# Layer norm, latent attention, balanced expert routing and expert feed-forward

A Trainium2 kernel in raw Bass, and a series of changes to it. Each change is traced through the code, then its result is given.

`build` loads constants and then runs `layer_norm_stage`, `attention_stage` and `ffn_stage`, each made of one program per engine inside an `nc.Block()`, ordered by hand-counted semaphores. The layer-norm stage takes the sixteen sequences in groups of four: the DVE and Pool compute statistics, the DVE and ACT write the two halves of `zb`, and the PE produces router scores. The attention stage walks each sequence through eight head pairs, with float32 operands split into a rounded part and a remainder; the PE multiplies, ACT rounds and exponentiates, and the DVE and Pool form remainders, maxima and sums. Search rounds of the token routing run between the pairs, and Pool scatters the resulting `order`. The feed-forward stage gathers rows by that order, and several semaphores start with a count so that the first use of a buffer does not block.

## The inputs

The reference program's inputs, by name, type and shape:

~~~text
L0_attn_x: float32 [16, 512, 256]
L0_attn_w_down_q: float32 [128, 256]
L0_attn_w_down_kv: float32 [128, 256]
L0_attn_w_up_q: float32 [1024, 128]
L0_attn_w_up_k: float32 [1024, 128]
L0_attn_w_up_v: float32 [1024, 128]
L0_attn_w_out: float32 [256, 1024]
L0_attn_ln_scale: float32 [256]
L0_attn_ln_bias: float32 [256]
L0_ffn_centroids: float32 [8, 256]
L0_ffn_ln_g: float32 [256]
L0_ffn_ln_b: float32 [256]
L0_ffn_w1: float32 [8, 256, 1024]
L0_ffn_b1: float32 [8, 1024]
L0_ffn_w2: float32 [8, 1024, 256]
L0_ffn_b2: float32 [8, 256]
~~~

## The kernel

This version passes the check below. Parts that the changes do not touch are left out, as marked.

~~~python
from contextlib import ExitStack
import numpy as np
import concourse.bass as bass
from concourse import mybir
F32 = mybir.dt.float32
F32R = mybir.dt.float32r
I32 = mybir.dt.int32
ACT = mybir.ActivationFunctionType
ALU = mybir.AluOpType
AX = mybir.AxisListType
RADD = bass.bass_isa.ReduceOp.add
P = 128
S = 512
D = 256
KD = D // P
H = 16
DH = 64
L = 128
PAIRS = H // 2
TQ = S // P
E = 8
FF = 1024
NF = FF // P
EPS = 1e-5
SCALE = 1.0 / 8.0
BIG = -3.0e38
SHIFTS = [28, 25, 22, 19, 16, 13, 10, 7, 4, 1, 0]
CANDS = 7
MROWS = 2 * TQ
def layer_norm_stage(nc, t, B):
    sem = {}
    with ExitStack() as c:
        def sb(name, shape, dt=F32):
            return c.enter_context(nc.sbuf_tensor(name, shape, dt))
        for n in (*(f"{w}{k}" for w in ("x_loaded", "stored") for k in range(4)), "stats_ready", "aggr_ready", "rows_ready", "z_ready", "base_ready",
                  "zt_full", "norm_ready", "score_full", "score_copied", "tile_full", "tile_copied", "pool_step", "passed"):
            sem[n] = c.enter_context(nc.semaphore("ln_" + n))
        GB = min(4, B)
# ... lines 39 to 43 left out
        zb = sb("ln_zb", [P, GB, TQ, 2 * D])
        normT = sb("ln_normT", [P, 2, KD, S])
        scoreT = sb("ln_scoreT", [E, 2, S])
        ps_z = c.enter_context(nc.psum_tensor("ln_ps_z", [P, 2, KD, S], F32))
        ps_s = c.enter_context(nc.psum_tensor("ln_ps_s", [E, 2, S], F32))
        ps_t = c.enter_context(nc.psum_tensor("ln_ps_t", [P, 2, S], F32))
        block = c.enter_context(nc.Block())
        ROWS0, SLOT0 = GB, 2
        @block.sync
        def _(sp):
            with sp.Fori(0, B // GB) as i:
                for k in range(GB):
                    sp.wait_ge(sem["base_ready"], GB * i + k + 1)
                    sp.wait_ge(sem["z_ready"], GB * i + k + 1)
                    sp.dma_start(x[:, k], t["x"][GB * i + k].rearrange("(t p) d -> p t d", p=P)).then_inc(sem[f"x_loaded{k}"], 16)
                for k in range(GB):
                    sp.wait_ge(sem["z_ready"], GB * i + k + 1 + ROWS0)
                    sp.wait_ge(sem["base_ready"], GB * i + k + 1 + ROWS0)
                    sp.dma_start(t["rows_by_seq"][GB * i + k], zb[:, k]).then_inc(sem[f"stored{k}"], 16)
            for k in range(GB):
                sp.wait_ge(sem[f"stored{k}"], 16 * (B // GB) + 16)
        @block.vector
        def _(dve):
            with dve.Fori(0, B // GB) as i:
                for k in range(GB):
                    dve.wait_ge(sem[f"x_loaded{k}"], 16 * i + 16)
                    for q in range(TQ):
                        last = nc.vector.bn_stats(st[:, k, q], x[:, k, q])
                last.then_inc(sem["stats_ready"], 1)
                dve.wait_ge(sem["stats_ready"], i + 1)
                dve.sem_inc(sem["passed"], 1)
                for k in range(GB):
                    for q in range(TQ):
                        last = nc.vector.bn_aggr(mv[:, k, q], st[:, k, q])
                last.then_inc(sem["aggr_ready"], 1)
                dve.wait_ge(sem["rows_ready"], i + 1)
                for k in range(GB):
                    dve.wait_ge(sem[f"stored{k}"], 16 * i + 16)
                    for q in range(TQ):
                        last = nc.vector.tensor_scalar(zb[:, k, q, 0:D], x[:, k, q], mv[:, k, q, 0:1],
                                                       rows[:, 0, k, q:q + 1], ALU.subtract, ALU.mult)
                    last.then_inc(sem["z_ready"], 1)
                for k in range(GB + 1):
                    if k < GB:
                        dve.wait_ge(sem["score_full"], GB * i + k + 1 + SLOT0)
                        nc.vector.tensor_copy(scoreT[:, k % 2], ps_s[:, k % 2]).then_inc(sem["score_copied"], 1)
                    if k:
                        j = k - 1
                        dve.wait_ge(sem["tile_full"], GB * i + j + 1)
                        nc.vector.tensor_copy(
                            t["scores"][:, :, bass.ds((GB * i + j) * TQ, TQ)],
                            ps_t[:, j % 2, 0:TQ * E].rearrange("p (t e) -> p e t", e=E)).then_inc(sem["tile_copied"], 1)
        @block.gpsimd
        def _(pool):
            nc.gpsimd.memset(tmp[:, 7], -0.5).then_inc(sem["pool_step"], 1)
            pool.sem_inc(sem["base_ready"], ROWS0)
            pool.sem_inc(sem["z_ready"], ROWS0)
            for k in range(GB):
                pool.sem_inc(sem[f"stored{k}"], 16)
            with pool.Fori(0, B // GB) as i:
                pool.wait_ge(sem["aggr_ready"], i + 1)
                mean = mv[:, :, :, 0]
                var = mv[:, :, :, 1]
                steps = [
                    lambda: nc.gpsimd.tensor_scalar(tmp[:, 0], var, EPS, None, ALU.add),
                    lambda: nc.gpsimd.tensor_tensor(tmp[:, 1], tmp[:, 0], tmp[:, 7], ALU.pow),
                    lambda: nc.gpsimd.tensor_tensor(tmp[:, 2], var, tmp[:, 1], ALU.mult),
                    lambda: nc.gpsimd.tensor_tensor(tmp[:, 3], tmp[:, 2], tmp[:, 1], ALU.mult),
                    lambda: nc.gpsimd.tensor_scalar(tmp[:, 4], tmp[:, 3], EPS, None, ALU.add),
                    lambda: nc.gpsimd.tensor_tensor(tmp[:, 5], tmp[:, 4], tmp[:, 7], ALU.pow),
                    lambda: nc.gpsimd.tensor_tensor(rows[:, 0], tmp[:, 5], tmp[:, 1], ALU.mult),
                    lambda: nc.gpsimd.tensor_scalar(rows[:, 1], tmp[:, 1], 2.0, 1.0, ALU.mult, ALU.add),
                    lambda: nc.gpsimd.tensor_tensor(tmp[:, 6], mean, tmp[:, 1], ALU.mult),
                ]
                for j, step in enumerate(steps):
                    pool.wait_ge(sem["pool_step"], 9 * i + j + 1)
                    pool.sem_inc(sem["passed"], 1)
                    step().then_inc(sem["pool_step"], 1)
                pool.wait_ge(sem["pool_step"], 9 * i + 10)
                pool.sem_inc(sem["passed"], 1)
                nc.gpsimd.tensor_scalar(rows[:, 2], tmp[:, 6], -2.0, None, ALU.mult).then_inc(sem["rows_ready"], 1)
        @block.scalar
        def _(act):
            with act.Fori(0, B // GB) as i:
                act.wait_ge(sem["rows_ready"], i + 1)
                for j in range(GB + 1):
                    if j < GB:
                        act.wait_ge(sem[f"stored{j}"], 16 * i + 16)
                        for q in range(TQ):
                            last = nc.scalar.activation(zb[:, j, q, D:2 * D], x[:, j, q], ACT.Identity,
                                                        bias=rows[:, 2, j, q:q + 1], scale=rows[:, 1, j, q:q + 1])
                        last.then_inc(sem["base_ready"], 1)
                    if j:
                        k = j - 1
                        act.wait_ge(sem["zt_full"], GB * i + k + 1)
                        act.wait_ge(sem["score_full"], GB * i + k + 1)
                        for kd in range(KD):
                            last = nc.scalar.activation(normT[:, k % 2, kd], ps_z[:, k % 2, kd], ACT.Identity,
                                                        bias=t["ffn_b"][:, kd:kd + 1], scale=t["ffn_g"][:, kd:kd + 1])
                        last.then_inc(sem["norm_ready"], 1)
        @block.tensor
        def _(pe):
            for name in ("norm_ready", "score_copied", "tile_copied", "score_full"):
                pe.sem_inc(sem[name], SLOT0)
            with pe.Fori(0, B // GB) as i:
                for j in range(GB + 2):
                    if j < GB:
                        n = GB * i + j
                        pe.wait_ge(sem["z_ready"], n + 1 + ROWS0)
                        pe.wait_ge(sem["norm_ready"], n + 1)
                        for kd in range(KD):
                            for q in range(TQ):
                                last = nc.tensor.transpose(ps_z[:, j % 2, kd, q * P:(q + 1) * P],
                                                           zb[:, j, q, kd * P:(kd + 1) * P], t["ident"][:])
                        last.then_inc(sem["zt_full"], 1)
                    if 0 <= j - 1 < GB:
                        k = j - 1
                        n = GB * i + k
                        pe.wait_ge(sem["norm_ready"], n + 1 + SLOT0)
                        pe.wait_ge(sem["score_copied"], n + 1)
                        for kd in range(KD):
# ... lines 165 to 167 left out
                    if 0 <= j - 2 < GB:
                        k = j - 2
                        n = GB * i + k
                        pe.wait_ge(sem["score_copied"], n + 1 + SLOT0)
                        pe.wait_ge(sem["tile_copied"], n + 1)
                        pe.sem_inc(sem["passed"], 1)
# ... lines 174 to 177 left out
def attention_stage(nc, t, a, B):
    R = F32R
    NT = B * S // P
    C = B * S // E
    assert B == 2 * E
    with ExitStack() as c:
        def sb(name, shape, dt=F32):
            return c.enter_context(nc.sbuf_tensor("at_" + name, shape, dt))
        def sem(name):
            return c.enter_context(nc.semaphore("at_" + name))
        wq = sb("wq", [P, 2, 2, H * DH], R)
        wk = sb("wk", [P, 2, 2, H * DH], R)
        wv = sb("wv", [P, 2, H * DH], R)
        wd = sb("wd", [P, 2, KD, 2, L], R)
        wo = sb("wo", [P, PAIRS, D])
        cos = sb("cos", [P, S])
        sin = sb("sin", [P, S])
        own = sb("own", [MROWS, MROWS])
        gb = sb("gb", [P, 2, KD])
        with ExitStack() as w:
            raw = {n: w.enter_context(nc.sbuf_tensor("at_raw_" + n, s, F32)) for n, s in
                   (("wq", [P, 2, H * DH]), ("wk", [P, 2, H * DH]), ("wv", [P, H * DH]), ("wd", [P, KD, 2, L]))}
            got = w.enter_context(nc.semaphore("at_weights_loaded"))
            rounded = w.enter_context(nc.semaphore("at_weights_rounded"))
            split = w.enter_context(nc.semaphore("at_weights_split"))
            block = w.enter_context(nc.Block())
            loads = [
                (raw["wq"][:], a["wq"]), (raw["wk"][:], a["wk"]), (raw["wv"][:], a["wv"]),
                (raw["wd"][:, :, 0], a["wdqT"].rearrange("(k p) l -> p k l", p=P)),
                (raw["wd"][:, :, 1], a["wdkvT"].rearrange("(k p) l -> p k l", p=P)),
                (wo[:], a["woT"].rearrange("(h p) d -> p h d", p=P)),
                (cos[:], a["cos"]), (sin[:], a["sin"]), (own[:], a["own_tile"]),
                (gb[:, 0], a["attn_g"]), (gb[:, 1], a["attn_b"]),
            ]
            @block.sync
            def _(sp):
                for dst, src in loads:
                    sp.dma_start(dst, src).then_inc(got, 16)
                sp.wait_ge(got, 16 * len(loads))
            @block.vector
            def _(dve):
                dve.wait_ge(got, 16 * len(loads))
                for n, (name, dst) in enumerate((("wq", wq), ("wk", wk), ("wv", wv), ("wd", wd))):
                    nc.vector.tensor_copy(dst[:, 0], raw[name][:]).then_inc(rounded, 1)
                    dve.wait_ge(rounded, n + 1)
                    nc.vector.tensor_tensor(dst[:, 1], raw[name][:], dst[:, 0].bitcast(F32), ALU.subtract).then_inc(split, 1)
        zr = sb("zr", [P, TQ, D])
        h32 = sb("h32", [P, 2, S])
        hs = sb("hs", [P, 2, KD, S], R)
        cl = sb("cl", [P, 2, 2, S], R)
        V = sb("V", [P, TQ, H * DH])
        rot = sb("rot", [P, 4, S])
# ... lines 230 to 257 left out
        ring = [c.enter_context(nc.psum_tensor(f"at_ring{i}", [P, 2, S], F32)) for i in range(2)]
        mb = c.enter_context(nc.psum_tensor("at_maxima", [P, 2, S], F32))
        po = c.enter_context(nc.psum_tensor("at_out", [P, S], F32))
        xb = c.enter_context(nc.psum_tensor("at_mixed", [P, S], F32))
# ... lines 262 to 279 left out
        PER_SEQ = TQ + PAIRS * TQ + 2
# ... lines 281 to 298 left out
        LIST_AT = {("odd", 0): 4, ("odd", 1): 5, ("even_last", 1): 0}
        KINDS = ("even", "odd", "even_last", "odd_last")
        X = {kind: {u: n for n, u in enumerate(x_order(kind))} for kind in KINDS}
        X_EVEN, X_ODD, X_EVEN_LAST = [len(X[kind]) for kind in KINDS[:3]]
# ... lines 303 to 305 left out
        def x_at(xs, use):
            return xs[0] + X[xs[1]][use]
        ROUNDS = len(SHIFTS)
        SUMS = ROUNDS + 2
        assert SUMS - 1 == PAIRS + LIST_AT["odd", 0]
        def each_pair(engine, body):
            with engine.Fori(0, E - 1) as i:
                body(i, 0, False)
                body(i, 1, False)
            body(E - 1, 0, True)
            body(E - 1, 1, True)
        WHAT = {"qA": (wq, 0, 0), "qB": (wq, 1, 0), "kA": (wk, 0, 1), "kB": (wk, 1, 1)}
        block = c.enter_context(nc.Block())
        @block.sync
        def _(sp):
            def load_z(b):
                sp.dma_start(zr[:], t["rows_by_seq"][b][:, :, 0:D]).then_inc(z_loaded, 16)
            def body(i, odd, last_two):
                b, last = 2 * i + odd, last_two and odd == 1
                if not last:
                    sp.wait_ge(res_stored, 16 * b + STORED0)
                    sp.sem_inc(reload, 1)
                    load_z(b + 1)
                    sp.wait_ge(ring_full, ring_at(b, "z") + 1)
                else:
                    sp.wait_ge(res_stored, 16 * b + STORED0)
                sp.sem_inc(reload, 1)
                sp.dma_start(zr[:], t["rows_by_seq"][b][:, :, D:2 * D]).then_inc(res_loaded, 16)
                sp.wait_ge(out_done, b + 1 + OUT0)
                sp.dma_start(t["rows_by_seq"][b][:, :, D:2 * D], zr[:]).then_inc(res_stored, 16)
            load_z(0)
            sp.wait_ge(ring_full, 1)
            sp.sem_inc(res_stored, STORED0)
            each_pair(sp, body)
            sp.wait_ge(res_stored, 16 * B + STORED0)
        @block.tensor
        def _(pe):
            T = nc.tensor
# ... lines 344 to 374 left out
            def project(n, what, p, seq):
# ... lines 376 to 382 left out
                mm3(xb[:], [w[:, i, swap, cols] for i in range(2)], [cl[:, i, which] for i in range(2)],
                    True, True).then_inc(x_full, 1)
            def maxima(g, p, j, b=None):
                par, head = p % 2, j // 2
# ... lines 387 to 390 left out
                if j == 0 and p == 1:
                    pe.wait_ge(out_done, b + OUT0)
                if j % 2 == 0:
                    pe.wait_ge(alo_ready, 2 * g + head + 1)
                for i in range(2):
                    q = 2 * (j % 2) + i
                    last = T.matmul(mb[:, i], qC[:, par, head, q * P:(q + 1) * P], kA[:, par, head], start=True, stop=True)
                last.then_inc(m_full, 1)
            def maxima_rows(g):
                pe.wait_ge(m_read, 4 * g + 4)
                T.transpose(mb[0:MROWS, 0, 0:P], mx[:], t["ident"][:]).then_inc(mt_full, 1)
            def scores(b, g, p, kt):
                par = p % 2
                n = ring_at(b, "S", p, kt)
                slot = ring_slot(n, ring_local(b, "S", p, kt))
                if kt == 0:
                    pe.wait_ge(m_rows, g + 1)
                    pe.wait_ge(qlo_ready, 2 * g + 2)
                    pe.wait_ge(kb_ready, g + 1)
                keys = slice(kt * P, (kt + 1) * P)
# ... lines 411 to 414 left out
                last.then_inc(ring_full, 1)
            def times_v(b, g, p, kt):
                if kt == 0:
                    pe.wait_ge(o_done, g + O0)
                pe.wait_ge(ring_read, ring_at(b, "S", p, kt) + 1)
                for head in range(2):
# ... lines 421 to 423 left out
                if kt == TQ - 1:
                    last.then_inc(pv_full, 1)
            def denominators(xs, g, p):
                pe.wait_ge(x_read, x_at(xs, ("den", p)))
                pe.wait_ge(summed, 3 * g + 3 + SUM0)
                for head in range(2):
                    last = T.matmul(xb[head * DH:(head + 1) * DH], t["ones"][:, 0:DH], psum_k[:, head], start=True, stop=True)
                last.then_inc(x_full, 1)
            def earlier(xs, e, j):
                pe.wait_ge(x_read, x_at(xs, ("list", j)))
                pe.wait_ge(rt_list, 2 * e + (1 if xs[1] == "even_last" else j + 1))
                T.matmul(xb[:, 0:NT], t["before"][:], w[:, 8 + j], start=True, stop=True)
                T.matmul(xb[:, NT:2 * NT], t["ones"][:], w[:, 8 + j], start=True, stop=True).then_inc(x_full, 1)
            def out_pair(b, p):
                pe.wait_ge(o_done, PAIRS * b + p + 1 + O0)
                for q in range(TQ):
                    last = T.matmul(mb[:, q // 2, (q % 2) * D:(q % 2 + 1) * D], oT[:, p, q * P:(q + 1) * P], wo[:, p],
                                    start=(p == 0 and q % 2 == 0), stop=(p == PAIRS - 1), skip_group_check=True)
                if p == PAIRS - 1:
                    last.then_inc(out_full, 1)
            def body(i, odd, last_two):
                b, last = 2 * i + odd, last_two and odd == 1
                xs = x_uses(i, odd, last_two)
                values(b)
                for p in range(PAIRS):
# ... lines 449 to 452 left out
                    def proj(what):
                        if ahead:
                            project(x_at(xs, (what, p + 2)), what, p + 2, b + (p + 2) // PAIRS)
                    def mxs(j):
                        if nxt:
                            maxima(g + 1, p + 1, j, b)
# ... lines 459 to 466 left out
                    proj("qA")
                    if p:
                        times_v(*prev, 2)
                    mxs(1)
                    proj("qB")
                    scores(b, g, p, 2)
                    mxs(2)
                    proj("kA")
                    if p:
                        times_v(*prev, 3)
                    mxs(3)
                    scores(b, g, p, 3)
                    proj("kB")
                    if nxt:
                        maxima_rows(g + 1)
                    if p == 4 and not last:
# ... lines 483 to 508 left out
        def _(act):
            A = nc.scalar
# ... lines 511 to 524 left out
            def latent(b, n, last_use):
# ... lines 526 to 531 left out
                A.copy(cl[:, 0], h32[:]).then_inc(chi_ready, 1)
            def rounded(g, p, head, ring_done):
                par, s = p % 2, slice(head * DH, (head + 1) * DH)
                o = slice((1 - head) * DH, (2 - head) * DH)
# ... lines 536 to 541 left out
                if head == 0:
                    act.wait_ge(kr_ready, g + 1)
                A.copy(kA[s, par, head], kr[s]).then_inc(hi_ready, 1)
            def rounded_k(p):
                par = p % 2
# ... lines 547 to 549 left out
            def exps(b, g, p, kt):
                n = ring_at(b, "S", p, kt)
                act.wait_ge(ring_full, n + 1)
                if kt == 0:
                    act.wait_ge(pv_full, g - 1 + PV0)
                    act.wait_ge(summed, 3 * g - 3 + SUM0)
                A.activation(probs[:, p % 2, kt], ring[ring_local(b, "S", p, kt) % 2][:], ACT.Exp, scale=SCALE).then_inc(ring_read, 1)
            def body(i, odd, last_two):
                b, last = 2 * i + odd, last_two and odd == 1
                xs = x_uses(i, odd, last_two)
                for kt in range(TQ):
                    n = ring_at(b, "V", 0, kt)
                    act.wait_ge(ring_full, n + 1)
                    if kt == 0:
                        act.wait_ge(pv_full, PAIRS * b + PV0)
                    A.copy(V[:, kt].rearrange("p (n s) -> p n s", n=2), ring[kt % 2][:]).then_inc(ring_read, 1)
                for p in range(PAIRS):
                    g = PAIRS * b + p
                    nxt = not last or p + 1 < PAIRS
                    done = ring_at(b, "V") if p == 0 else ring_at(b, "S", p - 1, TQ - 1) + 1
                    if nxt:
                        rounded(g + 1, p + 1, 0, done)
                    exps(b, g, p, 0)
                    if nxt:
                        rounded(g + 1, p + 1, 1, None)
                    exps(b, g, p, 1)
                    if nxt:
                        rounded_k(p + 1)
                    exps(b, g, p, 2)
                    exps(b, g, p, 3)
                    if p == 4 and not last:
                        normed(b + 1, ring_at(b, "z"))
                    if p == 5 and not last:
                        latent(b + 1, ring_at(b, "c"), x_at(xs, ("kB", PAIRS - 1)) + 1)
# ... lines 584 to 591 left out
        def _(dve):
            V_ = nc.vector
            steps, first_step = [0], [0]
            neg, K, thr = one[:, 0:1], one[:, 1:2], cur[:, 0:1]
            def link(ins):
                ins.then_inc(rt_step, 1)
                steps[0] += 1
                dve.wait_ge(rt_step, first_step[0] + steps[0])
# ... lines 600 to 667 left out
            STEPS = 3 + 9 + 6 * ROUNDS + 8 + 1 + 3 + 3 + 3 + 3 + 4
# ... lines 669 to 681 left out
            def route_second(e, xs, last_two, k):
# ... lines 683 to 692 left out
                elif k == ROUNDS + 2:
                    route_place(xs)
                    route_remove()
                    assert steps[0] == STEPS, (steps[0], STEPS)
            def k_rest(g, p, head):
                par, s = p % 2, slice(head * DH, (head + 1) * DH)
                o = slice((1 - head) * DH, (2 - head) * DH)
                dve.wait_ge(hi_ready, 2 * g + head + 1)
                V_.tensor_tensor(kA[o, par, head], kr[s], kA[s, par, head].bitcast(F32), ALU.subtract).then_inc(alo_ready, 1)
            def q_rest(g, p):
                V_.tensor_tensor(qD[0:DH, p % 2, 1], qr[DH:P], qC[DH:P, p % 2, 1].bitcast(F32), ALU.subtract).then_inc(qlo_ready, 1)
            def reduce(g, j):
                dve.wait_ge(m_full, 4 * g + j + 1)
                V_.tensor_reduce(mx[:, 2 * j:2 * j + 2], mb[:], AX.X, ALU.max, negate=True).then_inc(m_read, 1)
            def rotate(n, what, g):
                dve.wait_ge(x_full, n + 1)
# ... lines 709 to 713 left out
            def row_maxima(g, p):
                dve.wait_ge(mt_full, g + 1)
                par = p % 2
                V_.tensor_tensor(qD[DH:DH + MROWS, par].rearrange("r h (t n) -> r (h t) n", t=TQ),
                                 mb[0:MROWS, 0, 0:P].unsqueeze(1).broadcast_to([MROWS, MROWS, P]),
                                 own[:].unsqueeze(2).broadcast_to([MROWS, MROWS, P]), ALU.mult).then_inc(m_rows, 1)
            def den_rows(xs, g, p):
                dve.wait_ge(x_full, x_at(xs, ("den", p)) + 1)
# ... lines 722 to 727 left out
            def normalise(b, last, g, p):
                dve.wait_ge(rec_step, 2 * g + 2)
                dve.wait_ge(pv_full, g + 1 + PV0)
                if p == 0:
                    dve.wait_ge(out_full, b + OUT0)
                V_.tensor_tensor(oT[:, p], po[:], rec[:], ALU.mult).then_inc(o_done, 1)
            def body(i, odd, last_two):
                b, last = 2 * i + odd, last_two and odd == 1
                xs = x_uses(i, odd, last_two)
                for p in range(PAIRS):
# ... lines 738 to 740 left out
                    def turn(what):
                        if ahead:
                            rotate(x_at(xs, (what, p + 2)), what, g + 2)
                    def red(j):
                        if nxt:
                            reduce(g + 1, j)
# ... lines 747 to 753 left out
                        k_rest(g + 1, p + 1, 1)
                    turn("qA")
                    if p:
                        reciprocals(xs, g - 1, p - 1)
                    red(1)
                    turn("qB")
                    if nxt:
                        q_rest(g + 1, p + 1)
                    red(2)
                    turn("kA")
                    red(3)
                    if p:
                        normalise(b, last, g - 1, p - 1)
                    turn("kB")
                    if nxt:
                        row_maxima(g + 1, p + 1)
                    route_second(i, xs, last_two, PAIRS * odd + p)
                g = PAIRS * b + PAIRS - 1
                den_rows(xs, g, PAIRS - 1)
                reciprocals(xs, g, PAIRS - 1)
                normalise(b, last, g, PAIRS - 1)
                dve.wait_ge(out_full, b + 1 + OUT0)
                dve.wait_ge(res_loaded, 16 * b + 16)
                V_.tensor_tensor(zr[:].rearrange("p (i q) d -> p i (q d)", i=2), zr[:].rearrange("p (i q) d -> p i (q d)", i=2),
                                 mb[:], ALU.add).then_inc(out_done, 1)
            ROUTE0 = 5
            link(V_.memset(avail[:], 1.0))
            link(V_.memset(pen[:], 0.0))
            link(V_.memset(pos[:], 0.0))
            link(V_.memset(nrem[:, 0:1], float(B * S)))
            link(V_.memset(nrem[:, 1:2], 0.0))
            assert steps[0] == ROUTE0
            for par in range(2):
                last = V_.memset(kB[DH:DH + MROWS, par].bitcast(F32), 1.0)
            last.then_inc(start, 1)
            dve.sem_inc(out_done, OUT0)
            dve.sem_inc(out_full, OUT0)
            dve.sem_inc(o_done, O0)
            dve.sem_inc(pv_full, PV0)
            dve.sem_inc(summed, SUM0)
            for p in range(2):
                for j, what in enumerate(("qA", "qB", "kA", "kB")):
                    rotate(4 * p + j, what, p)
                if p == 0:
                    for head in range(2):
                        k_rest(0, 0, head)
                    q_rest(0, 0)
            for j in range(4):
                reduce(0, j)
            row_maxima(0, 0)
            each_pair(dve, body)
        @block.gpsimd
        def _(pool):
            G = nc.gpsimd
            def rest(dst, src, hi, ready, n, done):
                pool.wait_ge(ready, n)
                G.tensor_tensor(dst, src, hi.bitcast(F32), ALU.subtract).then_inc(done, 1)
            def q_rest(g, p):
                pool.wait_ge(hi_ready, 2 * g + 1)
                G.tensor_tensor(qD[0:DH, p % 2, 0], qr[0:DH], qC[0:DH, p % 2, 0].bitcast(F32), ALU.subtract).then_inc(qlo_ready, 1)
            def sum_q(n, g):
                pool.wait_ge(x_read, n + 1)
                if not (isinstance(g, int) and g == 0):
                    pool.wait_ge(hi_ready, 2 * g)
                    pool.wait_ge(qlo_ready, 2 * g)
                G.tensor_tensor(qr[:], rot[:, 0], rot[:, 1], ALU.add).then_inc(qr_ready, 1)
            def sum_k(n, g):
                pool.wait_ge(x_read, n + 1)
# ... lines 822 to 825 left out
            def sum_partitions(e, j):
                width = CANDS if 1 <= j <= ROUNDS else 1
                pool.wait_ge(rt_count, SUMS * e + j + 1)
                pool.sem_inc(rt_asked, 1)
                G.partition_all_reduce(tot[:, 0:width], cnt[:, 0:width], P, RADD).then_inc(rt_total, 1)
            def scatter_order(columns):
                for j in columns:
                    if j == 0:
                        pool.wait_ge(rt_rows, 1)
                    pool.indirect_dma_start(t["order"], bass.IndirectOffsetOnAxis(ap=posi[:, j:j + 1], axis=0),
                                            t["token_ids"][:, j:j + 1], None).then_inc(rt_scattered, 16)
            def add(b, g, p, kt, free=None):
                pool.wait_ge(ring_read, ring_at(b, "S", p, kt) + 1)
                if kt == 1:
                    pool.wait_ge(x_full, free)
                    src = probs[:, p % 2, 0]
                else:
                    pool.wait_ge(summed, 3 * g + kt - 1 + SUM0)
                    src = psum_k[:]
                G.tensor_tensor(psum_k[:], src, probs[:, p % 2, kt], ALU.add).then_inc(summed, 1)
            def body(i, odd, last_two):
                b, last = 2 * i + odd, last_two and odd == 1
                xs = x_uses(i, odd, last_two)
                for p in range(PAIRS):
                    g = PAIRS * b + p
                    ahead = not last or p + 2 < PAIRS
                    nxt = not last or p + 1 < PAIRS
                    free = xs[0] if p == 0 else x_at(xs, ("den", p - 1)) + 1
                    add(b, g, p, 1, free)
                    if not last_two and PAIRS * odd + p < SUMS:
                        sum_partitions(i, PAIRS * odd + p)
                    if nxt:
                        q_rest(g + 1, p + 1)
                    if ahead:
                        sum_q(x_at(xs, ("qB", p + 2)), g + 2)
                    add(b, g, p, 2)
                    if ahead:
                        sum_k(x_at(xs, ("kB", p + 2)), g + 2)
                    add(b, g, p, 3)
                    if p == 4 and not last:
                        rest(hs[:, 1], h32[:], hs[:, 0], hhi_ready, b + 2, hlo_ready)
                    if p == 5 and not last:
                        rest(cl[:, 1], h32[:], cl[:, 0], chi_ready, b + 2, clo_ready)
                    if last_two:
                        k = PAIRS * odd + p
                        scatter_order(range(NT * (k - 1) // (2 * PAIRS - 1), NT * k // (2 * PAIRS - 1)) if k else ())
            pool.wait_ge(start, 1)
            rest(hs[:, 1], h32[:], hs[:, 0], hhi_ready, 1, hlo_ready)
            rest(cl[:, 1], h32[:], cl[:, 0], chi_ready, 1, clo_ready)
            for p in range(2):
                sum_q(4 * p + 1, p)
                sum_k(4 * p + 3, p)
                if p == 0:
                    q_rest(0, 0)
            each_pair(pool, body)
            pool.wait_ge(rt_scattered, 16 * NT)
def ffn_stage(nc, t, a, B):
    R = F32R
    C = B * S // E
    UT = min(S, C)
    TU = UT // P
    UNITS = C // UT
    CT = C // P
    NB = 2 * UNITS
    AHEAD = NB // 2
    out_rows = t["out"].rearrange("b s d -> (b s) d")
    with ExitStack() as c:
        def sb(name, shape, dt=F32):
            return c.enter_context(nc.sbuf_tensor("ff_" + name, shape, dt))
        def sem(name):
            return c.enter_context(nc.semaphore("ff_" + name))
# ... lines 897 to 909 left out
        ps_z = c.enter_context(nc.psum_tensor("ff_ps_z", [P, KD, S], F32))
        ps_h = c.enter_context(nc.psum_tensor("ff_ps_h", [P, 4, S], F32))
        ps_o = c.enter_context(nc.psum_tensor("ff_ps_o", [P, 2, S], F32))
# ... lines 913 to 924 left out
        block = c.enter_context(nc.Block())
        def each(engine_loop, body):
            if E // 2 > 1:
                with engine_loop(0, E // 2 - 1) as i:
                    body(i, False)
            body(E // 2 - 1, True)
        @block.sync
        def _(sp):
            def load(e, k, expert):
                load_small(k, expert)
                sp.dma_start(raw1[:], a["w1"][expert].rearrange("(k p) f -> p k f", p=P)).then_inc(w_loaded, 16)
                sp.dma_start(raw2[:], a["w2"][expert].rearrange("(n p) d -> p n d", p=P)).then_inc(w_loaded, 16)
            def load_small(k, expert):
                src = t["order"].rearrange("(e t p) o -> e p (t o)", p=P, e=E)[expert]
                sp.dma_start(idx[k][:], src, allow_slow_non_contiguous=True).then_inc(small[k], 16)
                sp.dma_start(b1[k][:], a["b1"][expert]).then_inc(small[k], 16)
                sp.dma_start(b2[k][:], a["b2"][expert].unsqueeze(0).broadcast_to([P, D])).then_inc(small[k], 16)
            def body(i, last):
                for k in range(2):
                    if last and k == 1:
                        break
                    e = 2 * i + k
                    sp.wait_ge(w_split, 2 * (e + 1))
                    sp.sem_inc(reload, 1)
                    for u in range(UNITS * (1 - k), UNITS * (2 - k)):
                        sp.wait_ge(scattered[u], 16 * TU * (i + k) + SC0)
                        sp.sem_inc(reload, 1)
                    load(e, 1 - k, e + 1)
            load(0, 0, 0)
            sp.sem_inc(added, A0)
            sp.sem_inc(gelu_done, G0)
            sp.sem_inc(down_done, H0)
            each(sp.Fori, body)
        @block.gpsimd
        def _(pool):
            G = nc.gpsimd
# ... lines 961 to 989 left out
            def body(i, last):
                for u in range(NB):
                    end = last and u == NB - 1
                    if not (last and u + AHEAD >= NB):
                        gather(i, u + AHEAD)
                    bias(i, u)
                    if not end:
                        rest(i, u + 1)
                    scatter(i, u)
# ... lines 999 to 1007 left out
        def _(pe):
            T = nc.tensor
# ... lines 1010 to 1047 left out
            def body(i, last):
                for u in range(NB):
                    for f in range(NF):
                        up(i, u, f)
                        if f >= 2:
                            down(i, u, f - 2)
                        if f == 4 and not (last and u == NB - 1):
                            transposed(i, u + 1)
                    down(i, u, NF - 2)
                    down(i, u, NF - 1)
# ... lines 1058 to 1060 left out
        def _(act):
            A = nc.scalar
            def normed(i, u):
                n = NB * i + u
                par = u % 2
                act.wait_ge(z_full, n + 1)
                if not (isinstance(n, int) and n == 0):
                    act.wait_ge(n_lo, n)
                for kd in range(KD):
                    last = A.activation(n32[:, kd], ps_z[:, kd, 0:UT], ACT.Identity, bias=t["ffn_b"][:, kd:kd + 1],
                                        scale=t["ffn_g"][:, kd:kd + 1])
                    last.then_inc(z_read if kd else n32_half, 1)
                act.wait_ge(n32_half, n + 1)
                act.wait_ge(z_read, n + 1)
                A.copy(nT[par][:, 0], n32[:]).then_inc(n_hi, 1)
            def body(i, last):
                for u in range(NB):
                    k = u // UNITS
                    for f in range(NF):
                        n = NF * (NB * i + u) + f
                        act.wait_ge(up_full, n + 1)
                        if f == 0 and u % UNITS == 0:
                            act.wait_ge(small[k], 48 * (i + 1))
                        act.wait_ge(h_lo, n - 1 + L0)
                        A.activation(h32[:, f % 2], ps_h[:, f % 4, 0:UT], ACT.Gelu_apprx_tanh,
                                     bias=b1[k][:, f:f + 1]).then_inc(gelu_done, 1)
                        if f == 4 and not (last and u == NB - 1):
                            normed(i, u + 1)
            normed(0, 0)
            each(act.Fori, body)
        @block.vector
        def _(dve):
            V = nc.vector
            def convert(e, k, part):
# ... lines 1095 to 1097 left out
                if part % 2 == 0:
                    V.tensor_copy(dst[k][:, 0], src[:]).then_inc(w_rounded, 1)
                else:
                    dve.wait_ge(w_rounded, 2 * e + part // 2 + 1)
                    V.tensor_tensor(dst[k][:, 1], src[:], dst[k][:, 0].bitcast(F32), ALU.subtract).then_inc(w_split, 1)
            def body(i, last):
                for u in range(NB):
                    k = u // UNITS
                    for f in range(NF):
                        n = NF * (NB * i + u) + f
                        dve.wait_ge(gelu_done, n + 1 + G0)
                        dve.wait_ge(down_done, n - 3 + H0)
                        V.tensor_copy(hh[:, f % 4, 0], h32[:, f % 2]).then_inc(h_hi, 1)
                        dve.wait_ge(h_hi, n + 1)
                        V.tensor_tensor(hh[:, f % 4, 1], h32[:, f % 2], hh[:, f % 4, 0].bitcast(F32),
                                        ALU.subtract).then_inc(h_lo, 1)
                        if u % UNITS == UNITS - 1 and 3 <= f <= 6 and not (last and k == 1):
                            dve.wait_ge(added, NB * i + u + A0)
                            convert(2 * i + k + 1, 1 - k, f - 3)
                    dve.wait_ge(down_done, NF * (NB * i + u + 1) + H0)
                    dve.wait_ge(biased, NB * i + u + 1)
                    if TU == 4:
                        o = rows[u][:, :, D:2 * D]
                        last_add = V.tensor_tensor(o, ps_o[:].rearrange("p i (q d) -> p (i q) d", q=2), o, ALU.add)
                    else:
                        for q in range(TU):
                            o = rows[u][:, q, D:2 * D]
                            last_add = V.tensor_tensor(o, acc(q), o, ALU.add)
                    last_add.then_inc(added, 1)
# ... lines 1127 to 1130 left out
def build(nc, B, a, out, stages=4):
    T = B * S
    NT = T // P
    rows = nc.dram_tensor("rows_scratch", (T, 2 * D), F32).ap()
    order = nc.dram_tensor("order_scratch", (T, 1), I32).ap()
    with ExitStack() as c:
        def sb(name, shape, dt=F32):
            return c.enter_context(nc.sbuf_tensor(name, shape, dt))
# ... lines 1139 to 1143 left out
            "out": out,
            "ident": sb("ident", [P, P]),
            "ones": sb("ones", [P, P]),
            "ffn_g": sb("ffn_g", [P, KD]),
            "ffn_b": sb("ffn_b", [P, KD]),
        }
        scores_stack = c.enter_context(ExitStack())
        def sc(name, shape, dt=F32):
            return scores_stack.enter_context(nc.sbuf_tensor(name, shape, dt))
        t["scores"] = sc("scores", [P, E, NT])
        t["centT"] = sc("centT", [P, KD, E])
        t["before"] = sc("before", [P, P])
        t["token_ids"] = sc("token_ids", [P, NT], I32)
        t["cand_bits"] = sc("cand_bits", [P, len(SHIFTS), CANDS], I32)
        loaded = c.enter_context(nc.semaphore("consts_loaded"))
        with nc.Block() as block:
            @block.sync
            def _(sp):
                loads = [
                    (t["ident"][:], a["ident"]),
                    (t["before"][:], a["before"]),
                    (t["ones"][:], a["ones"]),
                    (t["ffn_g"][:], a["ffn_g"]),
                    (t["ffn_b"][:], a["ffn_b"]),
                    (t["centT"][:], a["centT"].rearrange("(k p) e -> p k e", p=P)),
                    (t["token_ids"][:], a["token_ids"]),
                    (t["cand_bits"][:], a["cand_bits"]),
                ]
                for dst, src in loads:
                    sp.dma_start(dst, src).then_inc(loaded, 16)
                sp.wait_ge(loaded, 16 * len(loads))
        layer_norm_stage(nc, t, B)
        if stages >= 3:
            attention_stage(nc, t, a, B)
        scores_stack.close()
        if stages >= 4:
            ffn_stage(nc, t, a, B)
def constants(B):
    NT = B * S // P
    p = np.arange(P)
    rounds = np.array([[c << s if (c << s) < 2**31 else 0 for c in range(1, CANDS + 1)] for s in SHIFTS], np.int64).astype(np.int32)
    inv_freq = 1.0 / 10000.0 ** (np.arange(0, DH, 2, dtype=np.float32) / DH)
# ... lines 1186 to 1201 left out
def arrays_of(inputs):
    i = {k: np.asarray(v) for k, v in inputs.items()}
    cc = np.ascontiguousarray
    B = i["L0_attn_x"].shape[0]
    def columns(v):
        return cc(v.reshape(-1, P).T)
# ... lines 1208 to 1219 left out
def kernel(**inputs):
# ... lines 1221 to 1223 left out
    B = arrays["x"].shape[0]
    nc = bacc.Bacc("TRN2", target_bir_lowering=False, num_devices=1)
    a = {n: nc.dram_tensor("in_" + n, v.shape, mybir.dt.from_np(v.dtype), kind="ExternalInput").ap() for n, v in arrays.items()}
    out = nc.dram_tensor("out", (B, S, D), F32, kind="ExternalOutput").ap()
# ... lines 1228 to 1231 left out
~~~

## The check

Each version is built for the chip and then run in the instruction-level simulator with its race detector on. The run must end, and the outputs must be finite and agree with the reference within bounds. A version can fail by a data race (a PSUM bank conflict among them), a semaphore race, a deadlock, NaN or inf, wrong values, a read of memory that it has not written, or a refusal by the build. The simulator fills memory that was never written with NaN and refuses most reads of bytes that still belong to an earlier tile.

## Change 1, to the kernel above

~~~diff
--- before.py
+++ after.py
@@ -776,6 +776,8 @@
                 dve.wait_ge(res_loaded, 16 * b + 16)
                 V_.tensor_tensor(zr[:].rearrange("p (i q) d -> p i (q d)", i=2), zr[:].rearrange("p (i q) d -> p i (q d)", i=2),
                                  mb[:], ALU.add).then_inc(out_done, 1)
+            for signal, count in ((out_done, OUT0), (out_full, OUT0), (o_done, O0), (pv_full, PV0), (summed, SUM0), (start, 1)):
+                dve.sem_inc(signal, count)
             ROUTE0 = 5
             link(V_.memset(avail[:], 1.0))
             link(V_.memset(pen[:], 0.0))
@@ -784,13 +786,7 @@
             link(V_.memset(nrem[:, 1:2], 0.0))
             assert steps[0] == ROUTE0
             for par in range(2):
-                last = V_.memset(kB[DH:DH + MROWS, par].bitcast(F32), 1.0)
-            last.then_inc(start, 1)
-            dve.sem_inc(out_done, OUT0)
-            dve.sem_inc(out_full, OUT0)
-            dve.sem_inc(o_done, O0)
-            dve.sem_inc(pv_full, PV0)
-            dve.sem_inc(summed, SUM0)
+                V_.memset(kB[DH:DH + MROWS, par].bitcast(F32), 1.0)
             for p in range(2):
                 for j, what in enumerate(("qA", "qB", "kA", "kB")):
                     rotate(4 * p + j, what, p)
~~~

The change moves the DVE's initial increments of `out_done`, `out_full`, `o_done`, `pv_full` and `summed` ahead of its opening memsets, and raises `start` by a `sem_inc` there instead of on the last `kB` memset. Two things are to be checked: whether the ones in `kB[DH:DH + MROWS]` are written before `scores` reads them, and whether each initial count lands before another engine increments that semaphore.

The two `V_.memset(kB[DH:DH + MROWS, par].bitcast(F32), 1.0)` now carry no increment, and `start` can reach 1 before they run. At `kt == 0`, `scores` waits with `pe.wait_ge(m_rows, g + 1)`, and `m_rows` rises when `row_maxima` completes. The DVE issues `row_maxima(0, 0)` after both memsets, with eight `rotate`, two `k_rest`, one `q_rest` and four `reduce` between them. Its queue is strict FIFO, so `m_rows` at 1 means that the ones are in both halves.

`out_done` and `o_done` are otherwise raised by later DVE instructions. The PE raises `out_full` at pair 7, behind `pe.wait_ge(o_done, PAIRS * b + p + 1 + O0)`, hence after eight `normalise`. It raises `pv_full` in `times_v` behind a score tile's `ring_read`. ACT gives that in `exps`, after passing `act.wait_ge(pv_full, PAIRS * b + PV0)`, so `PV0` has landed.

Pool raises `summed` behind `pool.wait_ge(start, 1)`, and `start` stands last in the tuple, after `summed`. The amounts are unchanged, so every initial count comes first.

Verdict: it passes the check.

Result: the version passed the check.

## Change 2, to the kernel above

~~~diff
--- before.py
+++ after.py
@@ -27,7 +27,7 @@
 SHIFTS = [28, 25, 22, 19, 16, 13, 10, 7, 4, 1, 0]
 CANDS = 7
 MROWS = 2 * TQ
-def layer_norm_stage(nc, t, B):
+def layer_norm_stage(nc, t, a, B):
     sem = {}
     with ExitStack() as c:
         def sb(name, shape, dt=F32):
@@ -47,6 +47,18 @@
         ps_z = c.enter_context(nc.psum_tensor("ln_ps_z", [P, 2, KD, S], F32))
         ps_s = c.enter_context(nc.psum_tensor("ln_ps_s", [E, 2, S], F32))
         ps_t = c.enter_context(nc.psum_tensor("ln_ps_t", [P, 2, S], F32))
+        raw = {n: sb("raw_" + n, s) for n, s in
+               (("wq", [P, 2, H * DH]), ("wk", [P, 2, H * DH]), ("wv", [P, H * DH]), ("wd", [P, KD, 2, L]))}
+        loads = [
+            (raw["wq"][:], a["wq"]), (raw["wk"][:], a["wk"]), (raw["wv"][:], a["wv"]),
+            (raw["wd"][:, :, 0], a["wdqT"].rearrange("(k p) l -> p k l", p=P)),
+            (raw["wd"][:, :, 1], a["wdkvT"].rearrange("(k p) l -> p k l", p=P)),
+            (t["wo"][:], a["woT"].rearrange("(h p) d -> p h d", p=P)),
+            (t["cos"][:], a["cos"]), (t["sin"][:], a["sin"]), (t["own"][:], a["own_tile"]),
+            (t["gb"][:, 0], a["attn_g"]), (t["gb"][:, 1], a["attn_b"]),
+        ]
+        weights_loaded, weights_rounded, weights_split = [
+            c.enter_context(nc.semaphore("weights_" + n)) for n in ("loaded", "rounded", "split")]
         block = c.enter_context(nc.Block())
         ROWS0, SLOT0 = GB, 2
         @block.sync
@@ -93,6 +105,13 @@
                         nc.vector.tensor_copy(
                             t["scores"][:, :, bass.ds((GB * i + j) * TQ, TQ)],
                             ps_t[:, j % 2, 0:TQ * E].rearrange("p (t e) -> p e t", e=E)).then_inc(sem["tile_copied"], 1)
+            dve.wait_ge(weights_loaded, 16 * len(loads))
+            names = ("wq", "wk", "wv", "wd")
+            for name in names:
+                nc.vector.tensor_copy(t[name][:, 0], raw[name][:]).then_inc(weights_rounded, 1)
+            for n, name in enumerate(names):
+                dve.wait_ge(weights_rounded, n + 1)
+                nc.vector.tensor_tensor(t[name][:, 1], raw[name][:], t[name][:, 0].bitcast(F32), ALU.subtract).then_inc(weights_split, 1)
         @block.gpsimd
         def _(pool):
             nc.gpsimd.memset(tmp[:, 7], -0.5).then_inc(sem["pool_step"], 1)
@@ -124,6 +143,8 @@
                 nc.gpsimd.tensor_scalar(rows[:, 2], tmp[:, 6], -2.0, None, ALU.mult).then_inc(sem["rows_ready"], 1)
         @block.scalar
         def _(act):
+            for dst, src in loads:
+                act.dma_start(dst, src).then_inc(weights_loaded, 16)
             with act.Fori(0, B // GB) as i:
                 act.wait_ge(sem["rows_ready"], i + 1)
                 for j in range(GB + 1):
@@ -185,42 +206,7 @@
             return c.enter_context(nc.sbuf_tensor("at_" + name, shape, dt))
         def sem(name):
             return c.enter_context(nc.semaphore("at_" + name))
-        wq = sb("wq", [P, 2, 2, H * DH], R)
-        wk = sb("wk", [P, 2, 2, H * DH], R)
-        wv = sb("wv", [P, 2, H * DH], R)
-        wd = sb("wd", [P, 2, KD, 2, L], R)
-        wo = sb("wo", [P, PAIRS, D])
-        cos = sb("cos", [P, S])
-        sin = sb("sin", [P, S])
-        own = sb("own", [MROWS, MROWS])
-        gb = sb("gb", [P, 2, KD])
-        with ExitStack() as w:
-            raw = {n: w.enter_context(nc.sbuf_tensor("at_raw_" + n, s, F32)) for n, s in
-                   (("wq", [P, 2, H * DH]), ("wk", [P, 2, H * DH]), ("wv", [P, H * DH]), ("wd", [P, KD, 2, L]))}
-            got = w.enter_context(nc.semaphore("at_weights_loaded"))
-            rounded = w.enter_context(nc.semaphore("at_weights_rounded"))
-            split = w.enter_context(nc.semaphore("at_weights_split"))
-            block = w.enter_context(nc.Block())
-            loads = [
-                (raw["wq"][:], a["wq"]), (raw["wk"][:], a["wk"]), (raw["wv"][:], a["wv"]),
-                (raw["wd"][:, :, 0], a["wdqT"].rearrange("(k p) l -> p k l", p=P)),
-                (raw["wd"][:, :, 1], a["wdkvT"].rearrange("(k p) l -> p k l", p=P)),
-                (wo[:], a["woT"].rearrange("(h p) d -> p h d", p=P)),
-                (cos[:], a["cos"]), (sin[:], a["sin"]), (own[:], a["own_tile"]),
-                (gb[:, 0], a["attn_g"]), (gb[:, 1], a["attn_b"]),
-            ]
-            @block.sync
-            def _(sp):
-                for dst, src in loads:
-                    sp.dma_start(dst, src).then_inc(got, 16)
-                sp.wait_ge(got, 16 * len(loads))
-            @block.vector
-            def _(dve):
-                dve.wait_ge(got, 16 * len(loads))
-                for n, (name, dst) in enumerate((("wq", wq), ("wk", wk), ("wv", wv), ("wd", wd))):
-                    nc.vector.tensor_copy(dst[:, 0], raw[name][:]).then_inc(rounded, 1)
-                    dve.wait_ge(rounded, n + 1)
-                    nc.vector.tensor_tensor(dst[:, 1], raw[name][:], dst[:, 0].bitcast(F32), ALU.subtract).then_inc(split, 1)
+        wq, wk, wv, wd, wo, cos, sin, own, gb = [t[n] for n in ("wq", "wk", "wv", "wd", "wo", "cos", "sin", "own", "gb")]
         zr = sb("zr", [P, TQ, D])
         h32 = sb("h32", [P, 2, S])
         hs = sb("hs", [P, 2, KD, S], R)
@@ -1147,6 +1133,16 @@
             "ffn_g": sb("ffn_g", [P, KD]),
             "ffn_b": sb("ffn_b", [P, KD]),
         }
+        attention_stack = c.enter_context(ExitStack())
+        for name, shape, dt in (
+            ("wq", [P, 2, 2, H * DH], F32R),
+            ("wk", [P, 2, 2, H * DH], F32R),
+            ("wv", [P, 2, H * DH], F32R),
+            ("wd", [P, 2, KD, 2, L], F32R),
+            ("wo", [P, PAIRS, D], F32), ("cos", [P, S], F32), ("sin", [P, S], F32),
+            ("own", [MROWS, MROWS], F32), ("gb", [P, 2, KD], F32),
+        ):
+            t[name] = attention_stack.enter_context(nc.sbuf_tensor("at_" + name, shape, dt))
         scores_stack = c.enter_context(ExitStack())
         def sc(name, shape, dt=F32):
             return scores_stack.enter_context(nc.sbuf_tensor(name, shape, dt))
@@ -1172,10 +1168,11 @@
                 for dst, src in loads:
                     sp.dma_start(dst, src).then_inc(loaded, 16)
                 sp.wait_ge(loaded, 16 * len(loads))
-        layer_norm_stage(nc, t, B)
+        layer_norm_stage(nc, t, a, B)
         if stages >= 3:
             attention_stage(nc, t, a, B)
         scores_stack.close()
+        attention_stack.close()
         if stages >= 4:
             ffn_stage(nc, t, a, B)
 def constants(B):
~~~

The change moves the attention weights and tables into tensors allocated in `build`, loads them from the ACT queue during `layer_norm_stage`, and rounds and splits the weights at the end of its DVE program. Two things are to be checked: whether `weights_loaded` and `weights_rounded` order every load and rounding before its readers, and whether the tensors of `attention_stack` fit beside the layer-norm buffers and outlive their last reader.

ACT issues eleven `act.dma_start(dst, src).then_inc(weights_loaded, 16)`. After its `Fori` the DVE waits for `16 * len(loads)`, which is 176, and eleven loads reach 176 only when each has given its full 16. Four copies then raise `weights_rounded` in order, and subtraction `n` waits for `n + 1`, which copy `n` supplies. The readers stand in the later `nc.Block()` of `attention_stage`. The kernel joins its engines at a block's end: the PE reads `ident` in `layer_norm_stage` with only SP's wait in the preceding block, and the old weights block left its `split` unawaited too.

Per partition, `attention_stack` takes 57392 bytes: 16384 each for `wq` and `wk`, 8192 for `wv`, 4096 for `wd`, 8192 for `wo`, 4096 for `cos` and `sin`, 48 for the rest. The raw copies take 22528, `zb`, `normT` and `scoreT` 45056, `x` by its use 16384, constants and score tables 4228. That is 145588 plus small statistics tiles, under the roughly 208 KiB of the Trainium skill's page "SBUF — State Buffer". `attention_stack.close()` follows `attention_stage` and precedes `ffn_stage`, so the tensors outlive their readers.

Verdict: it passes the check.

Result: the version passed the check.

## Change 3, to the kernel above

~~~diff
--- before.py
+++ after.py
@@ -470,10 +470,10 @@
                     mxs(1)
                     proj("qB")
                     scores(b, g, p, 2)
+                    if p:
+                        times_v(*prev, 3)
                     mxs(2)
                     proj("kA")
-                    if p:
-                        times_v(*prev, 3)
                     mxs(3)
                     scores(b, g, p, 3)
                     proj("kB")
@@ -757,13 +757,11 @@
                         reciprocals(xs, g - 1, p - 1)
                     red(1)
                     turn("qB")
-                    if nxt:
-                        q_rest(g + 1, p + 1)
                     red(2)
                     turn("kA")
-                    red(3)
                     if p:
                         normalise(b, last, g - 1, p - 1)
+                    red(3)
                     turn("kB")
                     if nxt:
                         row_maxima(g + 1, p + 1)
@@ -797,7 +795,6 @@
                 if p == 0:
                     for head in range(2):
                         k_rest(0, 0, head)
-                    q_rest(0, 0)
             for j in range(4):
                 reduce(0, j)
             row_maxima(0, 0)
@@ -808,9 +805,10 @@
             def rest(dst, src, hi, ready, n, done):
                 pool.wait_ge(ready, n)
                 G.tensor_tensor(dst, src, hi.bitcast(F32), ALU.subtract).then_inc(done, 1)
-            def q_rest(g, p):
-                pool.wait_ge(hi_ready, 2 * g + 1)
-                G.tensor_tensor(qD[0:DH, p % 2, 0], qr[0:DH], qC[0:DH, p % 2, 0].bitcast(F32), ALU.subtract).then_inc(qlo_ready, 1)
+            def q_rest(g, p, head):
+                par, s = p % 2, slice(head * DH, (head + 1) * DH)
+                pool.wait_ge(hi_ready, 2 * g + head + 1)
+                G.tensor_tensor(qD[0:DH, par, head], qr[s], qC[s, par, head].bitcast(F32), ALU.subtract).then_inc(qlo_ready, 1)
             def sum_q(n, g):
                 pool.wait_ge(x_read, n + 1)
                 if not (isinstance(g, int) and g == 0):
@@ -855,7 +853,8 @@
                     if not last_two and PAIRS * odd + p < SUMS:
                         sum_partitions(i, PAIRS * odd + p)
                     if nxt:
-                        q_rest(g + 1, p + 1)
+                        q_rest(g + 1, p + 1, 0)
+                        q_rest(g + 1, p + 1, 1)
                     if ahead:
                         sum_q(x_at(xs, ("qB", p + 2)), g + 2)
                     add(b, g, p, 2)
@@ -876,7 +875,8 @@
                 sum_q(4 * p + 1, p)
                 sum_k(4 * p + 3, p)
                 if p == 0:
-                    q_rest(0, 0)
+                    for head in range(2):
+                        q_rest(0, 0, head)
             each_pair(pool, body)
             pool.wait_ge(rt_scattered, 16 * NT)
 def ffn_stage(nc, t, a, B):
~~~

The change gives both heads of `q_rest` to Pool, issues `times_v(*prev, 3)` before `mxs(2)` on the PE, and places `normalise` before `red(3)` on the DVE. Two things are to be checked: whether `qD[0:DH, par, 1]` is written from the right rows, between its last reader and `scores`, and whether every wait in `normalise` can be met without the `m_read` of `red(3)`.

`q_rest(g + 1, p + 1, 1)` reads `qr[s]` and `qC[s, par, head]` at rows 64 to 127, the rows of head 1. The `add` before it waited for a score tile of pair `g`, so the PE has finished `scores` of `g - 1`, the last reader of this half. Two Pool increments still supply `qlo_ready`. In `normalise`, `pv_full` comes from `times_v(*prev, 3)`, now ahead of `mxs(2)`, and `reciprocals` is issued earlier, so `red(3)` is not needed.

What decides is Pool's own order. The output rows 0 to 63 belong to Q7 cores 0 to 3, so core 0 must read rows 64 to 79, core 4's slice. At `p == 0` of an even sequence, `sum_partitions(i, 0)` has just issued `partition_all_reduce` over all 128 partitions of `cnt`. The only waits after it are on `hi_ready`, which ACT raised in `rounded` before the `exps` that `add` had already awaited.

The Trainium skill's page "GPSIMD Engine Reference" says consecutive Pool instructions are no barrier between cores. Cores 0 and 4 can therefore read partitions 64 to 79 together, a data race that can corrupt data.

Verdict: it fails with a data race.

Result: the version failed with a data race.

~~~text
RaceCondition: Serialization hazard (Pool instruction with Q7 core 4 reading SBUF partitions 64-79 then Pool instruction with Q7 core 0 reading SBUF partitions 64-79): the earlier instruction is Pool instruction #60 and engine Pool is only synchronized with Pool instructions through #57 when the current instruction issues; two Q7 cores both reading, or both writing, the same 16 SBUF partitions at the same time can corrupt data and hang the Pool engine (seen on trn2 hardware). Make the Pool engine wait for the earlier instruction's completion before it issues the current one.
Earlier instruction:
I-7319 :  PL PartitionAllReduce out=[dt.float32@at_rt_tot_set:[[7, 128], [1, 1]]] in=[dt.float32@at_rt_cnt_set:[[7, 128], [1, 1]]] isa_opcode=240 verify=True op_name=PartitionAllReduce _channels=128 _reduce_op=ReduceOp.add  update:S[at_rt_total]++1
[cut]
~~~
